# Scan phase: the "+1" of the decay factor on GpSimd, its constant operand and the start-up ordering

A Trainium2 kernel in raw Bass, reviewed for correctness before it was run.

## The reference

~~~python
import numpy as np
import jax
import jax.numpy as jnp
def _softmax(x, axis=-1):
    return jax.nn.softmax(x, axis=axis)
def _gelu(x):
    return jax.nn.gelu(x, approximate=True)
def _silu(x):
    return jax.nn.silu(x)
def _sigmoid(x):
    return jax.nn.sigmoid(x)
def _layernorm(x, axis=-1, eps=1e-05):
    m = jnp.mean(x, axis=axis, keepdims=True)
    v = jnp.var(x, axis=axis, keepdims=True)
    return (x - m) / jnp.sqrt(v + eps)
def _scatter_add(tgt, idx, src, axis=0):
    return tgt.at[idx].add(src)
def _segment_sum(src, seg, n):
    return jax.ops.segment_sum(src, seg, n)
kernel_name = 'mk_adaln_ffn_d1_seqx_r8_727acf'
def setup_inputs(seed: int=0):
    np.random.seed(seed)
    _w = jnp.asarray
    def _rec_inputs():
        import jax
        import jax.numpy as jnp
        _rk = jax.random.key(seed)
        x = -0.0003929 + 0.9999 * jax.random.normal(jax.random.fold_in(_rk, 1), (128, 32, 128), jnp.float32)
        _lenS = 32 - jax.random.randint(jax.random.fold_in(_rk, 7), (128,), 0, max(1, 32 // 4) + 1, jnp.int32)
        _lenS2 = 32 - jax.random.randint(jax.random.fold_in(_rk, 8), (128,), 0, max(1, 32 // 4) + 1, jnp.int32)
        cond_2048 = 0.00782532 + 1.00527 * jax.random.normal(jax.random.fold_in(_rk, 11), (128, 256), jnp.float32)
        return (x, cond_2048)
    x, cond_2048 = _rec_inputs()
    def _L0_cond_setup():
        import jax, jax.numpy as jnp
        import numpy as np
        B, S, D_MODEL, D_INNER, D_STATE = (4, 512, 128, 256, 16)
        key = jax.random.key(seed)
        ks = jax.random.split(key, 12)
        inp = {'x': jax.random.normal(ks[0], (B, S, D_MODEL), jnp.float32), 't_emb': jax.random.normal(ks[1], (B, D_INNER), jnp.float32), 'W_in': jax.random.normal(ks[2], (2 * D_INNER, D_MODEL), jnp.float32) * 0.02, 'W_conv': jax.random.normal(ks[3], (D_INNER, 1, 4), jnp.float32) * 0.1, 'b_conv': jnp.zeros((D_INNER,), jnp.float32), 'ln_g': jnp.ones((D_INNER,), jnp.float32), 'ln_b': jnp.zeros((D_INNER,), jnp.float32), 'W_xproj': jax.random.normal(ks[4], (3 * D_STATE, D_INNER), jnp.float32) * 0.02, 'W_dt': jax.random.normal(ks[5], (D_STATE, D_STATE), jnp.float32) * 0.01, 'b_dt': jax.random.uniform(ks[6], (D_STATE,), jnp.float32) * 0.1, 'A_log': jax.random.normal(ks[7], (D_STATE,), jnp.float32) * 0.1, 'D': jnp.ones((D_INNER,), jnp.float32) * 0.1, 'W_out': jax.random.normal(ks[8], (D_MODEL, D_INNER), jnp.float32) * 0.02}
        return inp
    _L0_cond_all = _L0_cond_setup()
    _L0_cond_in = {k: v for k, v in _L0_cond_all.items() if k in ('W_in', 'W_conv', 'b_conv', 'ln_g', 'ln_b', 'W_xproj', 'W_dt', 'b_dt', 'A_log', 'D', 'W_out')}
    del _L0_cond_all
    def _L0_ffn_setup():
        import jax, jax.numpy as jnp
        import numpy as np
        DIM = 128
        DEPTH = 6
        HEADS = 16
        DIM_HEAD = 64
        WINDOW = 32
        INNER = HEADS * DIM_HEAD
        DIM_INNER = int(DIM * 4 * 2 / 3)
        QK_SCALE = 8.0
        def shift_tokens(t):
            a, s = jnp.split(t, 2, -1)
            s = jnp.pad(s, ((0, 0), (1, 0), (0, 0)))[:, :-1]
            return jnp.concatenate([a, s], -1)
        def l2norm(t):
            return t / jnp.maximum(jnp.linalg.norm(t, axis=-1, keepdims=True), 1e-12)
        def rotate_half(x):
            x1, x2 = jnp.split(x, 2, -1)
            return jnp.concatenate([-x2, x1], -1)
        def rotary_tables(n):
            half = jnp.arange(0, DIM_HEAD, 2, dtype=jnp.float32)
            inv_freq = 1.0 / 10000.0 ** (half / DIM_HEAD)
            t = jnp.arange(n, dtype=jnp.float32)
            freqs = t[:, None] * inv_freq[None, :]
            freqs = jnp.concatenate([freqs, freqs], -1)
            base_scale = (half + 0.4 * DIM_HEAD) / (1.4 * DIM_HEAD)
            power = (t - n // 2) / (WINDOW // 2)
            scale = base_scale[None, :] ** power[:, None]
            scale = jnp.concatenate([scale, scale], -1)
            return (freqs, scale)
        def local_attention(q, k, v):
            b, h, n, d = q.shape
            w = WINDOW
            nw = n // w
            bq = q.reshape(b, h, nw, w, d)
            bk = k.reshape(b, h, nw, w, d)
            bv = v.reshape(b, h, nw, w, d)
            def look(t):
                p = jnp.pad(t, ((0, 0), (0, 0), (1, 0), (0, 0), (0, 0)))
                return jnp.concatenate([p[:, :, :nw], p[:, :, 1:]], axis=3)
            bk2, bv2 = (look(bk), look(bv))
            seq = jnp.arange(n).reshape(nw, w)
            seq_p = jnp.pad(seq, ((1, 0), (0, 0)), constant_values=-1)
            jt = jnp.concatenate([seq_p[:nw], seq_p[1:]], axis=1)
            it = seq[:, :, None]
            jb = jt[:, None, :]
            mask = (it < jb) | (it > jb + w) | (jb == -1)
            sim = jnp.einsum('bhwie,bhwje->bhwij', bq, bk2) * QK_SCALE
            sim = jnp.where(mask, -jnp.finfo(sim.dtype).max, sim)
            attn = jax.nn.softmax(sim, -1)
            out = jnp.einsum('bhwij,bhwje->bhwie', attn, bv2)
            return out.reshape(b, h, n, d)
        def attn_layer(x, Wqkv, qs, ksc, Wo):
            b, n, _ = x.shape
            qkv = x @ Wqkv
            q, k, v = jnp.split(qkv, 3, -1)
            sh = lambda t: t.reshape(b, n, HEADS, DIM_HEAD).transpose(0, 2, 1, 3)
            q, k, v = (sh(q), sh(k), sh(v))
            q = l2norm(q) * qs
            k = l2norm(k) * ksc
            freqs, scale = rotary_tables(n)
            cos, sin = (jnp.cos(freqs), jnp.sin(freqs))
            q = q * cos * scale + rotate_half(q) * sin * scale
            inv = 1.0 / scale
            k = k * cos * inv + rotate_half(k) * sin * inv
            out = local_attention(q, k, v)
            out = out.transpose(0, 2, 1, 3).reshape(b, n, INNER)
            return out @ Wo
        def ffn_layer(x, g, bln, W1, b1, W2, b2):
            mu = x.mean(-1, keepdims=True)
            var = ((x - mu) ** 2).mean(-1, keepdims=True)
            xn = (x - mu) / jnp.sqrt(var + 1e-05) * g + bln
            hg = xn @ W1 + b1
            a, gate = jnp.split(hg, 2, -1)
            return a * jax.nn.gelu(gate, approximate=False) @ W2 + b2
        key = jax.random.key(seed)
        ks = jax.random.split(key, 8)
        B, N = (2, 256)
        init = lambda k, shape: jax.random.normal(k, shape, jnp.float32) * 0.02
        return {'x': jax.random.normal(ks[0], (B, N, DIM), jnp.float32), 'Wqkv': init(ks[1], (DEPTH, DIM, 3 * INNER)), 'q_scale': jnp.ones((DEPTH, DIM_HEAD), jnp.float32), 'k_scale': jnp.ones((DEPTH, DIM_HEAD), jnp.float32), 'Wo': init(ks[2], (DEPTH, INNER, DIM)), 'ln_g': jnp.ones((DEPTH, DIM), jnp.float32), 'ln_b': jnp.zeros((DEPTH, DIM), jnp.float32), 'W1': init(ks[3], (DEPTH, DIM, 2 * DIM_INNER)), 'b1': jnp.zeros((DEPTH, 2 * DIM_INNER), jnp.float32), 'W2': init(ks[4], (DEPTH, DIM_INNER, DIM)), 'b2': jnp.zeros((DEPTH, DIM), jnp.float32)}
    _L0_ffn_all = _L0_ffn_setup()
    _L0_ffn_in = {k: v for k, v in _L0_ffn_all.items() if k in ('Wqkv', 'q_scale', 'k_scale', 'Wo', 'ln_g', 'ln_b', 'W1', 'b1', 'W2', 'b2')}
    del _L0_ffn_all
    return {'x': x, 'cond_2048': cond_2048, 'L0_cond_W_in': _L0_cond_in['W_in'], 'L0_cond_W_conv': _L0_cond_in['W_conv'], 'L0_cond_b_conv': _L0_cond_in['b_conv'], 'L0_cond_ln_g': _L0_cond_in['ln_g'], 'L0_cond_ln_b': _L0_cond_in['ln_b'], 'L0_cond_W_xproj': _L0_cond_in['W_xproj'], 'L0_cond_W_dt': _L0_cond_in['W_dt'], 'L0_cond_b_dt': _L0_cond_in['b_dt'], 'L0_cond_A_log': _L0_cond_in['A_log'], 'L0_cond_D': _L0_cond_in['D'], 'L0_cond_W_out': _L0_cond_in['W_out'], 'L0_ffn_Wqkv': _L0_ffn_in['Wqkv'], 'L0_ffn_q_scale': _L0_ffn_in['q_scale'], 'L0_ffn_k_scale': _L0_ffn_in['k_scale'], 'L0_ffn_Wo': _L0_ffn_in['Wo'], 'L0_ffn_ln_g': _L0_ffn_in['ln_g'], 'L0_ffn_ln_b': _L0_ffn_in['ln_b'], 'L0_ffn_W1': _L0_ffn_in['W1'], 'L0_ffn_b1': _L0_ffn_in['b1'], 'L0_ffn_W2': _L0_ffn_in['W2'], 'L0_ffn_b2': _L0_ffn_in['b2']}
def reference(x, cond_2048, L0_cond_W_in, L0_cond_W_conv, L0_cond_b_conv, L0_cond_ln_g, L0_cond_ln_b, L0_cond_W_xproj, L0_cond_W_dt, L0_cond_b_dt, L0_cond_A_log, L0_cond_D, L0_cond_W_out, L0_ffn_Wqkv, L0_ffn_q_scale, L0_ffn_k_scale, L0_ffn_Wo, L0_ffn_ln_g, L0_ffn_ln_b, L0_ffn_W1, L0_ffn_b1, L0_ffn_W2, L0_ffn_b2):
    import jax
    import jax.numpy as jnp
    def _L0_cond_ref(x, t_emb, W_in, W_conv, b_conv, ln_g, ln_b, W_xproj, W_dt, b_dt, A_log, D, W_out):
        import jax, jax.numpy as jnp
        import numpy as np
        B, S, D_MODEL, D_INNER, D_STATE = (4, 512, 128, 256, 16)
        d_inner = W_conv.shape[0]
        d_state = A_log.shape[0]
        xr, gate = jnp.split(x @ W_in.T, 2, axis=-1)
        xr = xr + t_emb[:, None, :]
        xc = jax.lax.conv_general_dilated(xr.transpose(0, 2, 1), W_conv, (1,), [(3, 0)], feature_group_count=d_inner, dimension_numbers=('NCH', 'OIH', 'NCH')) + b_conv[None, :, None]
        xc = jax.nn.silu(xc).transpose(0, 2, 1)
        mu = xc.mean(-1, keepdims=True)
        var = xc.var(-1, keepdims=True)
        xn = (xc - mu) / jnp.sqrt(var + 1e-05) * ln_g + ln_b
        Bm, Cm, dt = jnp.split(xn @ W_xproj.T, 3, axis=-1)
        dt = jnp.tanh(dt @ W_dt.T + b_dt) * 0.01
        A = -jnp.tanh(A_log)
        Ad = 1.0 + dt * A
        Bd = Bm * jnp.minimum(jnp.linalg.norm(xn, axis=-1, keepdims=True), 1.0)
        h0 = jnp.zeros((xn.shape[0], d_state, d_inner), xn.dtype)
        def step(h, inputs):
            ad, bd, xt, ct = inputs
            h = jnp.clip(h * ad[:, :, None] + bd[:, :, None] * xt[:, None, :], -10.0, 10.0)
            yt = jnp.einsum('bd,bdh->bh', ct, h)
            return (h, yt)
        _, ys = jax.lax.scan(step, h0, (Ad.transpose(1, 0, 2), Bd.transpose(1, 0, 2), xn.transpose(1, 0, 2), Cm.transpose(1, 0, 2)))
        y = ys.transpose(1, 0, 2) + D * xn
        return y * jax.nn.silu(gate) @ W_out.T
    def _L0_ffn_ref(x, Wqkv, q_scale, k_scale, Wo, ln_g, ln_b, W1, b1, W2, b2):
        import jax, jax.numpy as jnp
        import numpy as np
        DIM = 128
        DEPTH = 6
        HEADS = 16
        DIM_HEAD = 64
        WINDOW = 32
        INNER = HEADS * DIM_HEAD
        DIM_INNER = int(DIM * 4 * 2 / 3)
        QK_SCALE = 8.0
        def shift_tokens(t):
            a, s = jnp.split(t, 2, -1)
            s = jnp.pad(s, ((0, 0), (1, 0), (0, 0)))[:, :-1]
            return jnp.concatenate([a, s], -1)
        def l2norm(t):
            return t / jnp.maximum(jnp.linalg.norm(t, axis=-1, keepdims=True), 1e-12)
        def rotate_half(x):
            x1, x2 = jnp.split(x, 2, -1)
            return jnp.concatenate([-x2, x1], -1)
        def rotary_tables(n):
            half = jnp.arange(0, DIM_HEAD, 2, dtype=jnp.float32)
            inv_freq = 1.0 / 10000.0 ** (half / DIM_HEAD)
            t = jnp.arange(n, dtype=jnp.float32)
            freqs = t[:, None] * inv_freq[None, :]
            freqs = jnp.concatenate([freqs, freqs], -1)
            base_scale = (half + 0.4 * DIM_HEAD) / (1.4 * DIM_HEAD)
            power = (t - n // 2) / (WINDOW // 2)
            scale = base_scale[None, :] ** power[:, None]
            scale = jnp.concatenate([scale, scale], -1)
            return (freqs, scale)
        def local_attention(q, k, v):
            b, h, n, d = q.shape
            w = WINDOW
            nw = n // w
            bq = q.reshape(b, h, nw, w, d)
            bk = k.reshape(b, h, nw, w, d)
            bv = v.reshape(b, h, nw, w, d)
            def look(t):
                p = jnp.pad(t, ((0, 0), (0, 0), (1, 0), (0, 0), (0, 0)))
                return jnp.concatenate([p[:, :, :nw], p[:, :, 1:]], axis=3)
            bk2, bv2 = (look(bk), look(bv))
            seq = jnp.arange(n).reshape(nw, w)
            seq_p = jnp.pad(seq, ((1, 0), (0, 0)), constant_values=-1)
            jt = jnp.concatenate([seq_p[:nw], seq_p[1:]], axis=1)
            it = seq[:, :, None]
            jb = jt[:, None, :]
            mask = (it < jb) | (it > jb + w) | (jb == -1)
            sim = jnp.einsum('bhwie,bhwje->bhwij', bq, bk2) * QK_SCALE
            sim = jnp.where(mask, -jnp.finfo(sim.dtype).max, sim)
            attn = jax.nn.softmax(sim, -1)
            out = jnp.einsum('bhwij,bhwje->bhwie', attn, bv2)
            return out.reshape(b, h, n, d)
        def attn_layer(x, Wqkv, qs, ksc, Wo):
            b, n, _ = x.shape
            qkv = x @ Wqkv
            q, k, v = jnp.split(qkv, 3, -1)
            sh = lambda t: t.reshape(b, n, HEADS, DIM_HEAD).transpose(0, 2, 1, 3)
            q, k, v = (sh(q), sh(k), sh(v))
            q = l2norm(q) * qs
            k = l2norm(k) * ksc
            freqs, scale = rotary_tables(n)
            cos, sin = (jnp.cos(freqs), jnp.sin(freqs))
            q = q * cos * scale + rotate_half(q) * sin * scale
            inv = 1.0 / scale
            k = k * cos * inv + rotate_half(k) * sin * inv
            out = local_attention(q, k, v)
            out = out.transpose(0, 2, 1, 3).reshape(b, n, INNER)
            return out @ Wo
        def ffn_layer(x, g, bln, W1, b1, W2, b2):
            mu = x.mean(-1, keepdims=True)
            var = ((x - mu) ** 2).mean(-1, keepdims=True)
            xn = (x - mu) / jnp.sqrt(var + 1e-05) * g + bln
            hg = xn @ W1 + b1
            a, gate = jnp.split(hg, 2, -1)
            return a * jax.nn.gelu(gate, approximate=False) @ W2 + b2
        for i in range(DEPTH):
            x = attn_layer(shift_tokens(x), Wqkv[i], q_scale[i], k_scale[i], Wo[i]) + x
            x = ffn_layer(shift_tokens(x), ln_g[i], ln_b[i], W1[i], b1[i], W2[i], b2[i]) + x
        return x
    x = x + _L0_ffn_ref(_L0_cond_ref(x, cond_2048, L0_cond_W_in, L0_cond_W_conv, L0_cond_b_conv, L0_cond_ln_g, L0_cond_ln_b, L0_cond_W_xproj, L0_cond_W_dt, L0_cond_b_dt, L0_cond_A_log, L0_cond_D, L0_cond_W_out), L0_ffn_Wqkv, L0_ffn_q_scale, L0_ffn_k_scale, L0_ffn_Wo, L0_ffn_ln_g, L0_ffn_ln_b, L0_ffn_W1, L0_ffn_b1, L0_ffn_W2, L0_ffn_b2)
    return x
_drawn_inputs = setup_inputs
def setup_inputs(seed=0):
    import zlib
    import numpy as np
    out = dict(_drawn_inputs(seed))
    spreads = {'L0_cond_b_conv': (0.0, 0.1),
     'L0_cond_ln_g': (1.0, 0.2),
     'L0_cond_ln_b': (0.0, 0.1),
     'L0_cond_D': (0.10000000149011612, 0.6),
     'L0_ffn_q_scale': (1.0, 0.6),
     'L0_ffn_k_scale': (1.0, 0.6),
     'L0_ffn_ln_g': (1.0, 0.6),
     'L0_ffn_ln_b': (0.0, 0.8),
     'L0_ffn_b1': (0.0, 0.472),
     'L0_ffn_b2': (0.0, 0.1)}
    factors = {'L0_cond_W_dt': 8.0, 'L0_cond_b_dt': 8.0, 'L0_cond_A_log': 8.0}
    for name, (base, spread) in spreads.items():
        noise = np.random.default_rng([zlib.crc32(name.encode()), seed]).standard_normal(out[name].shape)
        drawn = base * np.exp(spread * noise) if base else spread * noise
        out[name] = jnp.asarray(drawn.astype(out[name].dtype))
    for name, factor in factors.items():
        out[name] = (out[name] * factor).astype(out[name].dtype)
    return out
~~~

## The kernel before

This version passed the check below.

Parts that the change does not touch are left out, as marked.

~~~python
from contextlib import ExitStack
import numpy as np
import concourse.bass as bass
from concourse import mybir
F32 = mybir.dt.float32
BF16 = mybir.dt.bfloat16
F32R = mybir.dt.float32r
ALU = mybir.AluOpType
ACT = mybir.ActivationFunctionType
AX = mybir.AxisListType
P = 128
B, S, DM = 128, 32, 128
DI, DS, TAPS = 256, 16, 4
NPROJ = 3 * DS
PS = 1
NB = 4
DEPTH, HEADS, DH = 6, 16, 64
INNER = HEADS * DH
HID = 341
QK_SCALE = 8.0
TOKENS = B * S
TILE_B = P // S
GT = 4
GTOK = GT * P
TILES = TOKENS // P
GROUPS = TILES // GT
NG = DEPTH * GROUPS
NT = NG * GT
HP = HEADS // 2
HBLK = [(0, 128), (128, 128), (256, HID - 256)]
LN_EPS = 1e-5
NORM_SHIFT = 20
NEG = -1e30
ROT_OPS = 6
FFN_DMAS = 10
EXP_LN = "natural_log_exp_and_others"
def wait_for(eng, sem, count):
    if isinstance(count, int) and count <= 0:
        return
    eng.wait_ge(sem, count)
def cond_block(nc, d, res):
    with ExitStack() as ctx:
        def sb(name, shape, dt=F32):
            return ctx.enter_context(nc.sbuf_tensor(name, shape, dt))
        def pb(name, shape):
            return ctx.enter_context(nc.psum_tensor(name, shape, F32))
        def sem(name):
            return ctx.enter_context(nc.semaphore(name))
# ... lines 49 to 53 left out
        wx = sb("c_wx", [NPROJ, DI])
        wxdt = sb("c_wxdt", [DS, DI])
        wdtT = sb("c_wdtT", [DS, DS])
        proj_w = sb("c_proj_w", [P, 2, NPROJ])
        wout = sb("c_wout", [DM, DI])
# ... lines 59 to 62 left out
        dskip = sb("c_dskip", [P, DI])
        bdt = sb("c_bdt", [P, DS])
        alog = sb("c_alog", [P, DS])
        neg_a = sb("c_neg_a", [P, DS])
        temb = sb("c_temb", [P, DI])
        tap_bias = sb("c_tap_bias", [P, TAPS, DI])
# ... lines 69 to 78 left out
        ln_tmp = sb("c_ln_tmp", [P, S])
        u = sb("c_u", [P, 2, DS, DI])
        sqs = u[:, :, 0:NB, :]
        nrm = sb("c_nrm", [P, S])
# ... lines 83 to 114 left out
        with nc.Block() as block:
            @block.sync
            def _(sp):
# ... lines 118 to 120 left out
                sp.dma_start(wout[:], d["W_out"]).then_inc(w_in_loaded, 16)
                sp.dma_start(wxdt[:], d["W_xproj"][2 * DS:NPROJ, :]).then_inc(w_in_loaded, 16)
                sp.dma_start(wdtT[:], d["W_dt"].rearrange("d e -> e d")).then_inc(w_in_loaded, 16)
                for k in range(4):
# ... lines 125 to 131 left out
            def _(pool):
# ... lines 133 to 138 left out
                for tile, name, n in ((bconv, "b_conv", DI), (lng, "ln_g", DI), (lnb, "ln_b", DI), (dskip, "D", DI),
                                      (bdt, "b_dt", DS), (alog, "A_log", DS)):
                    pool.dma_start(tile[:], row(name).to_broadcast([P, n])).then_inc(small_loaded, 16)
                pool.dma_start(temb[:], d["cond"]).then_inc(small_loaded, 16)
                with pool.Fori(0, S // NB) as b:
                    pool.wait_ge(scaled_done, b + 1)
                    x_b = xn[:, bass.ds(b * NB, NB), :]
                    pool.tensor_tensor(x_b, x_b, lnb[:].unsqueeze(1).to_broadcast([P, NB, DI]), ALU.add)\
                        .then_inc(shifted, 1)
            @block.tensor
            def _(pe):
# ... lines 150 to 158 left out
                for f in range(2):
                    last = pe.matmul(pgate[:, f * DS:(f + 1) * DS], wxdt[:, f * P:(f + 1) * P], wdtT[:],
                                     start=True, stop=True)
                last.then_inc(set_up, 1)
                pe.wait_ge(set_up_used, 4)
                pe.wait_ge(taps_ready, TAPS)
                def transpose_x(t, k):
                    if isinstance(t, int) and t >= S:
                        return
                    pe.wait_ge(x_loaded[k], (t // 4 + 1) * 16)
# ... lines 169 to 193 left out
            def _(act):
# ... lines 195 to 197 left out
                act.copy(woutT[:].rearrange("p f m -> p (f m)"), pconv[:, 0:2 * P]).then_inc(set_up_used, 1)
                act.copy(proj_w[:, :, 0:2 * DS],
                         pconv[:, 256:256 + 2 * NPROJ].rearrange("p (f n) -> p f n", f=2)[:, :, 0:2 * DS])\
                    .then_inc(set_up_used, 1)
                act.wait_ge(set_up, 3)
                act.copy(proj_w[:, :, 2 * DS:NPROJ], pgate[:, 0:2 * DS].rearrange("p (f n) -> p f n", f=2))\
                    .then_inc(set_up_used, 1)
                def xT_copy(t, k):
                    act.wait_ge(x_transposed, t + 1)
                    wait_for(act, oldest_read, t)
                    if not isinstance(t, int) or t >= 4:
                        wait_for(act, gate_done, t - 3)
                    act.copy(xT_ring[:, k, :], ptr[:, 0:P]).then_inc(xT_ready, 1)
# ... lines 211 to 248 left out
            def _(dve):
# ... lines 250 to 255 left out
                for t in range(TAPS):
# ... lines 257 to 259 left out
                    dve.tensor_tensor(tap_bias[:, t, :], tap_tmp[:], bconv[:] if t == 0 else tap_bias[:, t - 1, :],
                                      ALU.add).then_inc(chain, 1)
                    done += 1
                    dve.wait_ge(chain, done)
                def statistics(t, k):
# ... lines 265 to 268 left out
                    dve.wait_ge(stats_done, t + 1)
                    if not isinstance(t, int) or t:
                        keep(t - 1, k - 1)
                    dve.bn_aggr(mv_t[:, k % 2, :], stats[:, k % 2, :]).then_inc(aggr_done, 1)
                def keep(t, k):
                    dve.wait_ge(aggr_done, t + 1)
                    dve.tensor_copy(mv[:, bass.ds(t, 1), :].rearrange("p o c -> p (o c)"), mv_t[:, k % 2, :])\
                        .then_inc(mv_done, 1)
                def step(t, k):
                    dve.wait_ge(conv_done, t + 1)
                    wait_for(dve, silu_done, t - 1)
                    bias = tap_bias[:, min(t, TAPS - 1) if isinstance(t, int) else TAPS - 1, :]
                    dve.tensor_tensor(pre[:, k % 2, :], pconv[:, 0:DI], bias, ALU.add).then_inc(pre_ready, 1)
                for t in range(4):
                    step(t, t)
                    if t:
                        statistics(t - 1, t - 1)
                with dve.Fori(1, S // 4) as i:
                    for k in range(4):
                        step(i * 4 + k, k)
                        statistics(i * 4 + k - 1, (k - 1) % 4)
                statistics(S - 1, (S - 1) % 4)
                keep(S - 1, (S - 1) % 4)
                dve.wait_ge(rstd_ready, 1)
                def scaled(b):
                    for q in range(NB):
                        t = b * NB + q
                        x_t = xn[:, bass.ds(t, 1), :].rearrange("p o c -> p (o c)")
                        dve.tensor_scalar(x_t, x_t, mv[:, bass.ds(t, 1), 0], rstd[:, bass.ds(t, 1)],
                                          ALU.subtract, ALU.mult).then_inc(centred, 1)
                    dve.wait_ge(centred, NB * b + NB)
                    x_b = xn[:, bass.ds(b * NB, NB), :]
                    dve.tensor_tensor(x_b, x_b, lng[:].unsqueeze(1).to_broadcast([P, NB, DI]), ALU.mult)\
                        .then_inc(scaled_done, 1)
                def summed(b, k):
                    dve.wait_ge(sq_done, b + 1)
                    dve.reduce_sum(nrm[:, bass.ds(b * NB, NB)], sqs[:, k, :, :], AX.X).then_inc(sums_done, 1)
                scaled(0)
                scaled(1)
                with dve.Fori(1, S // NB // 2) as i:
                    for k in range(2):
                        scaled(i * 2 + k)
                        summed(i * 2 + k - 2, k)
                for k in range(2):
                    summed(S // NB - 2 + k, k)
                dve.wait_ge(sums_done, S // NB)
                dve.tensor_scalar(nrm[:], nrm[:], 1e-19, 1.0, ALU.max, ALU.min).then_inc(norm_clamped, 1)
                dve.wait_ge(nrm_ready, 2)
                dve.tensor_scalar(neg_a[:], neg_a[:], -0.01, None, ALU.mult).then_inc(chain, 1)
        scan_phase(nc, ctx, sb, sem, pb, dict(ident=ident, xn=xn, gate=gate, nrm=nrm, neg_a=neg_a, proj_w=proj_w,
                                              woutT=woutT, bdt=bdt, dskip=dskip, ptr=ptr, pproj=pgate, pconv=pconv, res=res))
def scan_phase(nc, ctx, sb, sem, pb, a):
    ident, xn, gate, nrm, neg_a = a["ident"], a["xn"], a["gate"], a["nrm"], a["neg_a"]
    proj_w, woutT, bdt, dskip, ptr, pproj, res = (a[k] for k in "proj_w woutT bdt dskip ptr pproj res".split())
    PAIRS = [(s, min(s + 2, DS)) for s in range(PS, DS, 2)]
    NPAIR = len(PAIRS)
    x_now = sb("s_x", [P, 2, DI])
    x_turn = sb("s_x_turn", [P, DI])
    xnT = sb("s_xnT", [P, 2, P])
    decay = sb("s_decay", [P, 2, DS])
    bd = sb("s_bd", [P, 2, DS])
    cm = sb("s_cm", [P, 2, DS])
    dtp = sb("s_dtp", [P, DS])
    dtt = sb("s_dtt", [P, DS])
    h = sb("s_h", [P, 2, DS, DI])
    side_u = sb("s_side_u", [P, 2, PS, DI])
    cdiag = sb("s_cdiag", [P, 2, DS, P])
    dx = sb("s_dx", [P, 2, DI])
    z = sb("s_z", [P, 2, DI])
    zT = sb("s_zT", [P, 2, P])
    py = [pb(f"s_py{k}", [P, 512]) for k in range(2)]
    pout = pb("s_pout", [P, 512])
    pzT = a["pconv"]
    pu = [pb(f"s_pu{k}", [P, 2, DI]) for k in range(2)]
    x_now_loaded = [sem(f"s_x_now_loaded{k}") for k in range(2)]
    x_turn_loaded, xT_done, xT_copied = sem("s_x_turn_loaded"), sem("s_xT_done"), sem("s_xT_copied")
    proj_done, proj_read, dt_pre, dt_tanh, decay_mul, decay_ready = (sem(n) for n in (
        "s_proj_done", "s_proj_read", "s_dt_pre", "s_dt_tanh", "s_decay_mul", "s_decay_ready"))
    side_u_ready, u_ready, u_read, h_ready = (sem(n) for n in (
        "s_side_u_ready", "s_u_ready", "s_u_read", "s_h_ready"))
    side_mul, side_ready = sem("s_side_mul"), sem("s_side_ready")
    cdiag_ready, dx_ready, y_done, z_ready = (sem(n) for n in (
        "s_cdiag_ready", "s_dx_ready", "s_y_done", "s_z_ready"))
    zT_done, zT_copied, out_done, res_written, zeroed = (sem(n) for n in (
        "s_zT_done", "s_zT_copied", "s_out_done", "s_res_written", "s_zeroed"))
    at = lambda buf, t: buf[:, bass.ds(t, 1), :].rearrange("p o c -> p (o c)")
    live = lambda t: not isinstance(t, int) or 0 <= t < S
    def turns(eng, turn):
        for t in range(-2, 4):
            turn(t, t % 2)
        with eng.Fori(2, S // 2 - 1) as i:
            for k in range(2):
                turn(i * 2 + k, k)
        for t in range(S - 2, S + 2):
            turn(t, t % 2)
    with nc.Block() as block:
        @block.sync
        def _(sp):
            def turn(t, k):
                if live(t + 2):
                    wait_for(sp, xT_done, t + 2)
                    sp.dma_start(x_turn[:], at(xn, t + 2)).then_inc(x_turn_loaded, 16)
                    wait_for(sp, u_ready, NPAIR * (t + 1))
                    sp.dma_start(x_now[:, k, :], at(xn, t + 2)).then_inc(x_now_loaded[k], 16)
            turns(sp, turn)
        @block.tensor
        def _(pe):
            def transpose_x(t):
                pe.wait_ge(x_turn_loaded, 16 * (t + 1))
                wait_for(pe, xT_copied, t)
                for f in range(2):
                    last = pe.transpose(ptr[:, f * P:(f + 1) * P], x_turn[:, f * P:(f + 1) * P], ident[:])
                last.then_inc(xT_done, 1)
            def project(t):
                pe.wait_ge(xT_copied, t + 1)
                wait_for(pe, proj_read, 2 * t)
                wait_for(pe, dt_pre, t)
# ... lines 386 to 388 left out
            def y_product(t, k):
# ... lines 390 to 393 left out
                pe.wait_ge(h_ready, t + 1)
                for s in range(DS):
                    last = pe.matmul(py[k][:, 0:DI], cdiag[:, k, s, :], h[:, k, s, :], start=False, stop=(s == DS - 1))
                last.then_inc(y_done, 1)
            def transpose_z(t, k):
# ... lines 399 to 403 left out
            def output(t):
                pe.wait_ge(zT_copied, t + 1)
                wait_for(pe, res_written, t)
                for f in range(2):
                    last = pe.matmul(pout[:, 0:P], woutT[:, f, :], zT[:, f, :], start=(f == 0), stop=(f == 1))
                last.then_inc(out_done, 1)
            def turn(t, k):
                if live(t + 2):
                    transpose_x(t + 2)
                if live(t - 2):
                    transpose_z(t - 2, k)
                if live(t + 2):
                    project(t + 2)
                if live(t - 2):
                    output(t - 2)
                if live(t):
                    y_product(t, k)
            turns(pe, turn)
        @block.scalar
        def _(act):
            def outer(t, k):
                act.wait_ge(proj_read, 2 * t + 1)
                act.wait_ge(x_now_loaded[k], 16 * (t // 2 + 1))
                wait_for(act, side_ready, t - 1)
                for s in range(PS):
                    last = act.activation(side_u[:, k, s, :], x_now[:, k, :], ACT.Copy, scale=bd[:, k, s:s + 1])
                last.then_inc(side_u_ready, 1)
                for q, (lo, hi) in enumerate(PAIRS):
                    wait_for(act, u_read, NPAIR * t + q - 1)
                    for s in range(lo, hi):
                        last = act.activation(pu[q % 2][:, s - lo, :], x_now[:, k, :], ACT.Copy, scale=bd[:, k, s:s + 1])
                    last.then_inc(u_ready, 1)
            def turn(t, k):
                if live(t + 1):
                    act.wait_ge(dt_pre, t + 2)
                    wait_for(act, decay_mul, t + 1)
                    act.activation(dtt[:], dtp[:], ACT.Tanh).then_inc(dt_tanh, 1)
                if live(t):
                    outer(t, k)
                if live(t + 2):
                    act.wait_ge(xT_done, t + 3)
                    wait_for(act, proj_done, t + 2)
                    act.copy(xnT[:].rearrange("p f b -> p (f b)"), ptr[:, 0:2 * P]).then_inc(xT_copied, 1)
                if live(t - 2):
                    act.wait_ge(zT_done, t - 1)
                    act.copy(zT[:].rearrange("p f b -> p (f b)"), pzT[:, 0:2 * P]).then_inc(zT_copied, 1)
                    act.wait_ge(out_done, t - 1)
                    act.copy(res[:].rearrange("p (b t) -> p b t", t=S)[:, :, bass.ds(t - 2, 1)],
                             pout[:, 0:P].rearrange("p (b o) -> p b o", o=1)).then_inc(res_written, 1)
            turns(act, turn)
        @block.gpsimd
        def _(pool):
            def turn(t, k):
                if live(t):
                    pool.wait_ge(decay_ready, t + 1)
                    if isinstance(t, int) and t == 0:
                        pool.wait_ge(zeroed, 1)
                    wait_for(pool, h_ready, t)
                    wait_for(pool, y_done, t - 1)
                    side = h[:, k, 0:PS, :]
                    pool.tensor_tensor(side, h[:, 1 - k, 0:PS, :], decay[:, k, 0:PS].unsqueeze(2)
                                       .to_broadcast([P, PS, DI]), ALU.mult).then_inc(side_mul, 1)
                    pool.wait_ge(side_mul, t + 1)
                    pool.wait_ge(side_u_ready, t + 1)
                    pool.tensor_tensor(side, side, side_u[:, k, :, :], ALU.add).then_inc(side_ready, 1)
                if live(t):
                    wait_for(pool, y_done, t - 1)
                    pool.tensor_tensor(dx[:, k, :], at(xn, t), dskip[:], ALU.mult).then_inc(dx_ready, 1)
                if live(t + 1):
                    pool.wait_ge(dt_tanh, t + 2)
                    wait_for(pool, h_ready, t)
                    pool.tensor_tensor(decay[:, 1 - k, :], dtt[:], neg_a[:], ALU.mult).then_inc(decay_mul, 1)
                    pool.wait_ge(decay_mul, t + 2)
                    pool.tensor_scalar(decay[:, 1 - k, :], decay[:, 1 - k, :], 1.0, None, ALU.add)\
                        .then_inc(decay_ready, 1)
                if live(t + 1):
                    pool.wait_ge(proj_read, 2 * (t + 1) + 2)
                    wait_for(pool, y_done, t)
                    pool.tensor_tensor(cdiag[:, 1 - k, :, :], ident[:].unsqueeze(1).to_broadcast([P, DS, P]),
                                       cm[:, 1 - k, :].unsqueeze(2).to_broadcast([P, DS, P]), ALU.mult)\
                        .then_inc(cdiag_ready, 1)
            turns(pool, turn)
        @block.vector
        def _(dve):
            def project(t, k):
                dve.wait_ge(proj_done, t + 1)
                wait_for(dve, u_ready, NPAIR * (t - 1))
                dve.tensor_scalar(bd[:, k, :], pproj[:, 0:DS], nrm[:, bass.ds(t, 1)], None, ALU.mult)\
                    .then_inc(proj_read, 1)
                wait_for(dve, cdiag_ready, t - 1)
                dve.tensor_copy(cm[:, k, :], pproj[:, DS:2 * DS]).then_inc(proj_read, 1)
                wait_for(dve, dt_tanh, t)
                dve.tensor_tensor(dtp[:], pproj[:, 2 * DS:NPROJ], bdt[:], ALU.add).then_inc(dt_pre, 1)
            def scan(t, k):
                dve.wait_ge(decay_ready, t + 1)
                wait_for(dve, h_ready, t)
                wait_for(dve, y_done, t - 1)
                for q, (lo, hi) in enumerate(PAIRS):
                    dve.wait_ge(u_ready, NPAIR * t + q + 1)
                    for s in range(lo, hi):
                        last = dve.scalar_tensor_tensor(h[:, k, s, :], h[:, 1 - k, s, :], decay[:, k, s:s + 1],
                                                        pu[q % 2][:, s - lo, :], ALU.mult, ALU.add)
                    last.then_inc(u_read, 1)
                dve.wait_ge(u_read, NPAIR * (t + 1))
                dve.wait_ge(side_ready, t + 1)
                flat = h[:, k, :, :].rearrange("p s c -> p (s c)")
                dve.tensor_scalar(flat, flat, 10.0, -10.0, ALU.min, ALU.max).then_inc(h_ready, 1)
            def gated(t, k):
                dve.wait_ge(y_done, t + 1)
                wait_for(dve, zT_done, t - 1)
                dve.tensor_tensor(z[:, k, :], py[k][:, 0:DI], at(gate, t), ALU.mult).then_inc(z_ready, 1)
            def turn(t, k):
                if live(t):
                    scan(t, k)
                if live(t + 2):
                    project(t + 2, k)
                if live(t - 1):
                    gated(t - 1, 1 - k)
            dve.memset(h[:, 1, :, :], 0.0).then_inc(zeroed, 1)
            dve.wait_ge(zeroed, 1)
            turns(dve, turn)
def stack(nc, d, res):
    with ExitStack() as ctx:
        def sb(name, shape, dt=F32):
            return ctx.enter_context(nc.sbuf_tensor(name, shape, dt))
        def pb(name, shape):
            return ctx.enter_context(nc.psum_tensor(name, shape, F32))
        def sem(name):
            return ctx.enter_context(nc.semaphore(name))
        ident = sb("ident_sb", [P, P])
        ident_b = sb("ident_b", [P, P], BF16)
        center = sb("center_sb", [P, P])
        mean = sb("mean_sb", [P, P])
        mask_f = sb("mask_f", [P, HEADS * S])
        mask_b = sb("mask_b", [P, HEADS * S], BF16)
        rot_const = sb("rot_const", [P, 4, DH])
        eps_c = sb("eps_c", [P, 1])
# ... lines 541 to 578 left out
        pg = pb("pg", [P, GTOK])
        names = """const_loaded mask_ready zeroed wqkv_loaded wo_loaded ffn_loaded
            qk_scale_loaded rot_ready w_hi_ready w_lo_ready xs_hi_ready xs_ready q_full k_full v_full
            sq_q sq_k sum_q sum_k clamp_q clamp_k ln_q ln_k inv_q inv_k
# ... lines 583 to 608 left out
        class Live:
            def __init__(self, i, j):
                k = i if isinstance(i, int) else 2
                n = k * GT + j
                last = NG if isinstance(i, int) else NG + 9
                nt = last * GT
                self.qkv = n < nt
# ... lines 616 to 619 left out
        with nc.Block() as block:
# ... lines 621 to 668 left out
            def _(pe):
# ... lines 670 to 755 left out
                def body(i):
                    for j in range(GT):
# ... lines 758 to 760 left out
                        extra = {
                            0: [old and (lambda: subtract_mean(i - 2)),
                                old and (lambda: variance(i - 2)),
                                old and (lambda: gate_block(i - 2, 0)),
                                None,
                                None],
                            1: [old and (lambda: gate_block(i - 2, 1)),
                                old and (lambda: gate_block(i - 2, 2)),
                                None,
                                old and (lambda: a_block(i - 2, 0)),
                                None],
                            2: [None,
                                old and (lambda: a_block(i - 2, 1)),
                                old and (lambda: a_block(i - 2, 2)),
                                None,
                                old and (lambda: down(i - 2))],
                            3: [None,
                                new and (lambda: project_out(i - 1, 0, HP // 2)),
                                new and (lambda: project_out(i - 1, HP // 2, HP)),
                                None,
                                None],
                        }[j]
                        slot = lambda k: extra[k]() if extra[k] else None
                        next(part, None)
                        slot(0)
                        if live.score:
                            transposes(n - 1, 0, "rot_q", ("pv_out", n - 2), "tq_done")
                        slot(1)
                        next(part, None)
                        if live.score:
                            transposes(n - 1, 1, "rot_k", ("tq_out", n), "tk_done")
                        slot(2)
                        next(part, None)
                        if live.score:
                            scores(n - 1)
# ... lines 796 to 800 left out
                pe.wait_ge(s["mask_ready"], 2)
                pe.wait_ge(s["zeroed"], 8)
                group_steps(pe, body, lambda l: None)
            @block.scalar
            def _(act):
# ... lines 806 to 820 left out
                def shift_hi(n, k):
                    at = bass.ds((n % TILES) * P, P)
                    act.wait_ge(s["res_ready"], n // GT + 1)
                    if not isinstance(n, int) or n >= 2:
                        act.wait_ge(s["v_full"], n - 1)
                    act.copy(xs_hi[0:64, k, :], res[0:64, at]).then_inc(s["xs_hi_ready"], 1)
                    late(act.copy, xs_hi[64:P, k, :], res[64:P, at]).then_inc(s["xs_hi_ready"], 1)
                def new_layer(l):
                    act.wait_ge(s["wqkv_loaded"], 16 * (l + 1))
                    if not isinstance(l, int):
                        act.wait_ge(s["v_full"], l * TILES)
                    for c in range(3):
                        at = slice(c * INNER, (c + 1) * INNER)
                        act.copy(w_hi[:, at], w_raw[:, at]).then_inc(s["w_hi_ready"], 1)
                def body(i):
                    for j in range(GT):
                        n, live = i * GT + j, Live(i, j)
                        u = 3 * j
                        if live.qkv:
                            square(0, u % 2, "q_full", n, "sq_q", ("sum_k", 0))
                        if live.prev2 and j == 1:
                            gate_bias(i - 2, 1)
                        if live.prev2 and j == 0:
                            act.wait_ge(s["center_done"], i - 1)
                            act.copy(fc[:], pg[:]).then_inc(s["fc_ready"], 1)
# ... lines 846 to 850 left out
                        if live.qkv:
                            inverse_norm(0, n, "clamp_q", "ln_q", "inv_q")
                        if live.prev2 and j == 0:
                            act.wait_ge(s["var_done"], i - 1)
                            act.activation(frs[:], pg[:], ACT.Ln, bias=eps_c[:]).then_inc(s["fln_done"], 1)
                            act.wait_ge(s["fln_done"], i - 1)
                            act.activation(frs[:], frs[:], ACT.Exp, scale=-0.5).then_inc(s["frs_ready"], 1)
                        if live.prev2 and j == 1:
                            gate_bias(i - 2, 2)
                        if live.qkv:
# ... lines 861 to 867 left out
                        if live.qkv:
                            inverse_norm(1, n, "clamp_k", "ln_k", "inv_k")
                            if not isinstance(n, int) or n + 1 < NT:
                                shift_hi(n + 1, (j + 1) % 2)
                        if live.prev2 and j == 0:
                            gate_bias(i - 2, 0)
                        if live.prev2 and j == 1:
                            act.wait_ge(s["gate_out"], 3 * (i - 1))
                            act.activation(gt[:], gt[:], ACT.Gelu).then_inc(s["gelu_done"], 1)
                            act.preload_act_table_set(EXP_LN)
                        if live.qkv:
                            act.wait_ge(s["v_full"], n + 1)
                            act.copy(v[:, j, :], pa[(u + 2) % 2][:]).then_inc(s["v_out"], 1)
                        if live.prev and j == 3:
                            at = (i - 1) % GROUPS * GTOK
                            act.wait_ge(s["res_attn"], i)
# ... lines 884 to 888 left out
                        if live.pv:
                            g = i if j >= 2 else i - 1
                            act.wait_ge(s["pv_done"], n - 1)
                            if j == 2 and (not isinstance(g, int) or g >= 2):
                                act.wait_ge(s["wo_done"], g - 1)
                            act.copy(oT[:, bass.ds(g % 2, 1), :, (j - 2) % GT, :].rearrange("p o h n -> p (o h) n"),
                                     px[:].rearrange("p (h n) -> p h n", n=P)).then_inc(s["pv_out"], 1)
                act.preload_act_table_set(EXP_LN)
                act.wait_ge(s["zeroed"], 8)
                shift_hi(0, 0)
                group_steps(act, body, new_layer)
            @block.vector
            def _(dve):
# ... lines 902 to 931 left out
                def gated(g, k):
# ... lines 933 to 936 left out
                    dve.scalar_tensor_tensor(gt[0:m, k, :], pg[0:m, :], b1[0:m, 0, k:k + 1], gt[0:m, k, :],
                                             ALU.add, ALU.mult).then_inc(s["h_ready"], 1)
                def body(i):
                    for j in range(GT):
                        n, live = i * GT + j, Live(i, j)
                        u = 3 * j
                        if live.qkv:
                            sum_squares(0, n, "sq_q", "sum_q", "clamp_q", "inv_q")
                        if live.prev2 and j == 2:
                            gated(i - 2, 1)
                        if live.qkv:
                            normalise(0, u % 2, n, "inv_q", "sin_q", "norm_q")
                        if live.pv:
                            turn_probs(n - 2, 0, 1)
                        if live.prev2 and j == 0:
                            dve.wait_ge(s["frs_ready"], i - 1)
                            dve.wait_ge(s["ffn_loaded"], ((i - 2) // GROUPS + 1) * FFN_DMAS * 16)
                            dve.tensor_tensor(fn[:], fc[:], frs[:], ALU.mult).then_inc(s["fn_mul"], 1)
                            dve.wait_ge(s["fn_mul"], i - 1)
                            dve.tensor_scalar(fn[:], fn[:], ln_par[:, 0:1], ln_par[:, 1:2], ALU.mult, ALU.add)\
                                .then_inc(s["fn_ready"], 1)
                        if live.qkv:
# ... lines 959 to 963 left out
                        if live.pv:
                            turn_probs(n - 2, 2, TILE_B)
                        if live.prev2 and j == 2:
                            gated(i - 2, 2)
                        if live.prev and j == 3:
                            dve.wait_ge(s["wo_done"], i)
                            r = res[:, bass.ds((i - 1) % GROUPS * GTOK, GTOK)]
                            dve.tensor_tensor(r, pg[:], r, ALU.add).then_inc(s["res_attn"], 1)
                        if live.qkv:
                            times_cos(0, i, n, "norm_q", "tq_done", "cos_q")
# ... lines 974 to 980 left out
                        if live.qkv:
                            times_cos(1, i, n, "norm_k", "tk_done", "cos_k")
                        if live.prev2 and j == 1:
                            gated(i - 2, 0)
                        if live.score:
# ... lines 986 to 988 left out
                            dve.reciprocal(rden[:], den[:]).then_inc(s["rden_done"], 1)
                        if live.prev2 and j == 2:
                            dve.wait_ge(s["w2_done"], i - 1)
                            r = res[:, bass.ds((i - 2) % GROUPS * GTOK, GTOK)]
                            dve.scalar_tensor_tensor(r, pg[:], ln_par[:, 2:3], r, ALU.add, ALU.add)\
                                .then_inc(s["res_ready"], 1)
                dve.memset(eps_c[:], LN_EPS).then_inc(s["zeroed"], 1)
                dve.memset(norm_c[:], 0.5 * NORM_SHIFT * float(np.log(2.0))).then_inc(s["zeroed"], 1)
                dve.memset(gt[:], 0.0).then_inc(s["zeroed"], 1)
                dve.wait_ge(s["const_loaded"], 5 * 16)
                dve.tensor_copy(ident_b[:], ident[:]).then_inc(s["mask_ready"], 1)
# ... lines 1000 to 1003 left out
            def _(pool):
# ... lines 1005 to 1023 left out
                def rotate(c, n, cos, sin, rot_done):
                    pool.wait_ge(s[sin], 2 * n + 2)
                    pool.wait_ge(s[cos], n + 1)
                    pool.tensor_tensor(qk_r[:, c, :], qk_r[:, c, :], qk_t[:, c, :], ALU.add).then_inc(s[rot_done], 1)
                def new_layer(l):
                    pool.wait_ge(s["qk_scale_loaded"], 32 * (l + 1))
                    if not isinstance(l, int):
                        pool.wait_ge(s["cos_k"], l * TILES)
                        pool.wait_ge(s["sin_k"], 2 * l * TILES)
# ... lines 1033 to 1040 left out
                def body(i):
                    for j in range(GT):
                        n, live = i * GT + j, Live(i, j)
                        if live.qkv and j == 0:
                            pool.wait_ge(s["rot_ready"], ROT_OPS * (i // GROUPS + 1))
                        if live.qkv:
                            times_sin(0, n, "norm_q", "sin_q", "rot_q")
                            times_sin(1, n, "norm_k", "sin_k", "rot_k")
                            if not isinstance(n, int) or n + 1 < NT:
                                shift_lo(n + 1, (j + 1) % 2)
                            rotate(0, n, "cos_q", "sin_q", "rot_q")
                            rotate(1, n, "cos_k", "sin_k", "rot_k")
                        if live.score:
                            pool.wait_ge(s["rden_done"], n)
                            pool.tensor_tensor(keys(pr[:]), keys(pr[:]), over(rden[:], S), ALU.mult)\
                                .then_inc(s["probs_done"], 1)
                pool.memset(kT[:], 0.0).then_inc(s["zeroed"], 1)
                pool.memset(pT[:], 0.0).then_inc(s["zeroed"], 1)
                pool.memset(xs_hi[:].bitcast(F32), 0.0).then_inc(s["zeroed"], 1)
                pool.memset(xs_lo[:].bitcast(F32), 0.0).then_inc(s["zeroed"], 1)
                pool.memset(fs[:], 0.0).then_inc(s["zeroed"], 1)
                pool.wait_ge(s["zeroed"], 8)
                pool.wait_ge(s["const_loaded"], 5 * 16)
                shift_lo(0, 0)
                group_steps(pool, body, new_layer)
def add_input(nc, d, res):
    with ExitStack() as ctx:
        def sb(name, shape):
            return ctx.enter_context(nc.sbuf_tensor(name, shape, F32))
        def sem(name):
            return ctx.enter_context(nc.semaphore(name))
# ... lines 1072 to 1074 left out
        pt = [ctx.enter_context(nc.psum_tensor(f"o_pt{k}", [P, GTOK], F32)) for k in range(2)]
# ... lines 1076 to 1079 left out
        with nc.Block() as block:
# ... lines 1081 to 1099 left out
            def _(dve):
                for g in range(GROUPS):
                    dve.wait_ge(turned, g + 1)
                    dve.wait_ge(x_loaded[g], 16)
                    dve.tensor_tensor(out[:, g].rearrange("p c m -> p (c m)"), pt[g % 2][:],
                                      x_in[:, g].rearrange("p c m -> p (c m)"), ALU.add).then_inc(added, 1)
def build(nc, d):
    with ExitStack() as ctx:
        ctx.enter_context(nc.allow_non_contiguous_dma(reason="small parameters laid out as columns"))
        res = ctx.enter_context(nc.sbuf_tensor("res", [DM, TOKENS], F32))
# ... lines 1110 to 1112 left out
_INS = {
# ... lines 1114 to 1120 left out
def _shape_constants():
    f = np.float32
    eye = np.eye(P, dtype=f)
    mean = np.full((P, P), 1.0 / DM, f)
    q, k = np.arange(P)[:, None] % S, np.arange(HEADS * S)[None, :] % S
    mask = np.where(k <= q, f(0), f(NEG))
    half = np.arange(0, DH, 2, dtype=f)
    inv_freq = f(1) / np.power(f(10000), half / f(DH))
    t = np.arange(S, dtype=f)
    freqs = t[:, None] * inv_freq[None, :]
    scale = ((half + f(0.4 * DH)) / f(1.4 * DH))[None, :] ** ((t - f(S // 2)) / f(S // 2))[:, None]
    cos, sin = np.cos(freqs), np.sin(freqs)
    row = lambda a, b: np.concatenate([a, b], -1)
    rot = np.concatenate([row(cos * scale, cos * scale), row(-sin * scale, sin * scale),
                          row(cos / scale, cos / scale), row(-sin / scale, sin / scale)], -1)
    rot = np.tile(rot, (P // S, 1))
    return {"ident": eye, "center": eye - mean, "mean": mean, "mask": mask.astype(f), "rot": rot.astype(f)}
def kernel(**inputs):
# ... lines 1139 to 1144 left out
    for name, a in arrays.items():
        maps[f"in_{name}"] = a
        d[name] = nc.dram_tensor(f"in_{name}", a.shape, mybir.dt.from_np(a.dtype), kind="ExternalInput").ap()
    d["out"] = nc.dram_tensor("out_0", (B, S, DM), F32, kind="ExternalOutput").ap()
# ... lines 1149 to 1152 left out
~~~

## The change

The decay factor of the recurrence is `1 + dt * A`, formed on GpSimd by a multiply and then an add of one. The change replaces the immediate form `pool.tensor_scalar(..., 1.0, None, ALU.add)` with a `tensor_tensor` add against a small constant tile `ones`, filled once by GpSimd before its turns begin. The start-up semaphore `zeroed` now covers both the zeroed state `h` and the constant. GpSimd therefore waits for both once at the top, instead of inside its turn at `t == 0`.

~~~diff
--- before.py
+++ after.py
@@ -326,8 +326,9 @@
     x_turn = sb("s_x_turn", [P, DI])
     xnT = sb("s_xnT", [P, 2, P])
     decay = sb("s_decay", [P, 2, DS])
     bd = sb("s_bd", [P, 2, DS])
+    ones = sb("s_ones", [P, DS])
     cm = sb("s_cm", [P, 2, DS])
     dtp = sb("s_dtp", [P, DS])
     dtt = sb("s_dtt", [P, DS])
     h = sb("s_h", [P, 2, DS, DI])
@@ -455,10 +456,8 @@
         def _(pool):
             def turn(t, k):
                 if live(t):
                     pool.wait_ge(decay_ready, t + 1)
-                    if isinstance(t, int) and t == 0:
-                        pool.wait_ge(zeroed, 1)
                     wait_for(pool, h_ready, t)
                     wait_for(pool, y_done, t - 1)
                     side = h[:, k, 0:PS, :]
                     pool.tensor_tensor(side, h[:, 1 - k, 0:PS, :], decay[:, k, 0:PS].unsqueeze(2)
@@ -473,16 +472,17 @@
                     pool.wait_ge(dt_tanh, t + 2)
                     wait_for(pool, h_ready, t)
                     pool.tensor_tensor(decay[:, 1 - k, :], dtt[:], neg_a[:], ALU.mult).then_inc(decay_mul, 1)
                     pool.wait_ge(decay_mul, t + 2)
-                    pool.tensor_scalar(decay[:, 1 - k, :], decay[:, 1 - k, :], 1.0, None, ALU.add)\
-                        .then_inc(decay_ready, 1)
+                    pool.tensor_tensor(decay[:, 1 - k, :], decay[:, 1 - k, :], ones[:], ALU.add).then_inc(decay_ready, 1)
                 if live(t + 1):
                     pool.wait_ge(proj_read, 2 * (t + 1) + 2)
                     wait_for(pool, y_done, t)
                     pool.tensor_tensor(cdiag[:, 1 - k, :, :], ident[:].unsqueeze(1).to_broadcast([P, DS, P]),
                                        cm[:, 1 - k, :].unsqueeze(2).to_broadcast([P, DS, P]), ALU.mult)\
                         .then_inc(cdiag_ready, 1)
+            pool.memset(ones[:], 1.0).then_inc(zeroed, 1)
+            pool.wait_ge(zeroed, 2)
             turns(pool, turn)
         @block.vector
         def _(dve):
             def project(t, k):
~~~

## The check

The check is the build for the chip, then a run in the instruction-level simulator with its race detector on. The run must end, and the outputs must be finite and agree with the reference within bounds. The ways it can end:

A. it passes
B. a data race: two accesses to the same memory (SBUF, PSUM or DRAM) that nothing orders, a PSUM bank conflict among them
C. a semaphore race: a wait that different increments can meet, or an increment or clear that is not ordered with a wait and can change what the wait sees
D. deadlock or hang: instructions wait on each other for ever, whether the build finds the cycle, the simulator stops, or the run times out
E. NaN or inf turns up in an output or on the way
F. wrong values: finite, but they differ from the reference by more than the check allows
G. a read of memory that was never written or still holds another tile's data, or an access out of bounds
H. the build refuses the kernel: no space, an operand or instruction that the hardware rules do not allow, or a check of the builder such as low-precision accumulation
I. the chip stops the program with an error

## The review, before the run

**Start-up semaphore `zeroed` (least trusted).** Before the change it had one producer, `dve.memset(h[:, 1, :, :], 0.0).then_inc(zeroed, 1)`, and two waits for 1, on VectorE and on GpSimd. Now `pool.memset(ones[:], 1.0).then_inc(zeroed, 1)` is a second producer on another engine, so the final count is 2.

GpSimd's wait was raised to match: `pool.wait_ge(zeroed, 2)`. Two is the total, so that wait names both memsets without ambiguity.

VectorE's wait was left at `dve.wait_ge(zeroed, 1)`. With two unordered producers, either memset can bring the count to 1. Nothing orders GpSimd's memset against VectorE's memset or against VectorE's wait, because both streams start together in the block.

The sizes make the wrong producer the likely one. `ones` is 16 fp32 elements per partition, while `h[:, 1]` is 16 × 256 = 4096. At one element per cycle and 0.96 GHz, VectorE's memset takes about 4.3 µs. GpSimd's increment can land first, and the wait then passes while `h` is still being written. The wait no longer proves what it was written to prove.

**Does this become a data race on `h`?** The first VectorE read of `h[:, 1]` is in `scan(0, 0)`, behind `dve.wait_ge(decay_ready, t + 1)`, that is, `decay_ready >= 1`. That increment comes from GpSimd's turn at `t = -1`, after `pool.wait_ge(zeroed, 2)`. The memset is therefore ordered before the read by another path. GpSimd's own read of `h[:, 1, 0:PS]` follows the same wait. The values should come out right, and the exposed fault is the semaphore itself.

**Convention elsewhere.** The visible semaphores that compute instructions raise have one producer engine, or are waited on at the full total. In `stack`, `zeroed` has producers on VectorE and GpSimd, but the visible waits ask for 8, all of them. The new partial wait on a shared semaphore breaks that pattern.

**`ones`.** It is written once by GpSimd and read only by GpSimd after `zeroed >= 2`, which includes its own memset. This closes the write-to-read hazard between GpSimd instructions. Nothing writes it later, and there is no uninitialised read.

**`decay`.** The multiply into `decay[:, 1 - k, :]`, the wait `decay_mul >= t + 2` and the increment of `decay_ready` are unchanged. Each still increments once per turn with `live(t + 1)`, so the counts match the waits over all 32 steps.

**Removed wait.** The `t == 0` wait on `zeroed` inside the turn is covered by the earlier wait for 2, since `turns(pool, turn)` starts after it.

**Deadlock.** VectorE's memset depends on nothing in this block, and neither does GpSimd's. The count reaches 2, so both waits are met.

**Hardware rules and space.** The new add has three SBUF operands of shape [128, 16] in fp32, with no PSUM on GpSimd. The in-place output matches its input exactly. `ones` costs 64 bytes per partition.

**Numerics.** Adding a tensor of 1.0 gives the same fp32 result as the immediate 1.0.

**Repair.** Give `ones` its own semaphore, or raise VectorE's wait to 2.

Chances: A 13%, B 6%, C 77%, D 1%, E 0.5%, F 0.5%, G 1%, H 1%, I 0%.

Forecast: C.

## The result

The version failed with a semaphore race.

~~~text
SemaphoreRace: DVE (I-1863) waits for semaphore $156 s_zeroed >= 1, which can be met by Pool (I-1693) (incremented it to 1) and also by DVE (I-1861) (incremented it to 2): on hardware the wait may pass after either.
~~~

## The repair

A later version passed the same check. Against the failing version:

~~~diff
--- before.py
+++ after.py
@@ -341,18 +341,19 @@
     pout = pb("s_pout", [P, 512])
     pzT = a["pconv"]
     pu = [pb(f"s_pu{k}", [P, 2, DI]) for k in range(2)]
     x_now_loaded = [sem(f"s_x_now_loaded{k}") for k in range(2)]
     x_turn_loaded, xT_done, xT_copied = sem("s_x_turn_loaded"), sem("s_xT_done"), sem("s_xT_copied")
     proj_done, proj_read, dt_pre, dt_tanh, decay_mul, decay_ready = (sem(n) for n in (
         "s_proj_done", "s_proj_read", "s_dt_pre", "s_dt_tanh", "s_decay_mul", "s_decay_ready"))
     side_u_ready, u_ready, u_read, h_ready = (sem(n) for n in (
         "s_side_u_ready", "s_u_ready", "s_u_read", "s_h_ready"))
+    ones_set = sem("s_ones_set")
     side_mul, side_ready = sem("s_side_mul"), sem("s_side_ready")
     cdiag_ready, dx_ready, y_done, z_ready = (sem(n) for n in (
         "s_cdiag_ready", "s_dx_ready", "s_y_done", "s_z_ready"))
     zT_done, zT_copied, out_done, res_written, zeroed = (sem(n) for n in (
         "s_zT_done", "s_zT_copied", "s_out_done", "s_res_written", "s_zeroed"))
     at = lambda buf, t: buf[:, bass.ds(t, 1), :].rearrange("p o c -> p (o c)")
     live = lambda t: not isinstance(t, int) or 0 <= t < S
     def turns(eng, turn):
         for t in range(-2, 4):
@@ -474,20 +475,21 @@
                     pool.tensor_tensor(decay[:, 1 - k, :], dtt[:], neg_a[:], ALU.mult).then_inc(decay_mul, 1)
                     pool.wait_ge(decay_mul, t + 2)
                     pool.tensor_tensor(decay[:, 1 - k, :], decay[:, 1 - k, :], ones[:], ALU.add).then_inc(decay_ready, 1)
                 if live(t + 1):
                     pool.wait_ge(proj_read, 2 * (t + 1) + 2)
                     wait_for(pool, y_done, t)
                     pool.tensor_tensor(cdiag[:, 1 - k, :, :], ident[:].unsqueeze(1).to_broadcast([P, DS, P]),
                                        cm[:, 1 - k, :].unsqueeze(2).to_broadcast([P, DS, P]), ALU.mult)\
                         .then_inc(cdiag_ready, 1)
-            pool.memset(ones[:], 1.0).then_inc(zeroed, 1)
-            pool.wait_ge(zeroed, 2)
+            pool.memset(ones[:], 1.0).then_inc(ones_set, 1)
+            pool.wait_ge(ones_set, 1)
+            pool.wait_ge(zeroed, 1)
             turns(pool, turn)
         @block.vector
         def _(dve):
             def project(t, k):
                 dve.wait_ge(proj_done, t + 1)
                 wait_for(dve, u_ready, NPAIR * (t - 1))
                 dve.tensor_scalar(bd[:, k, :], pproj[:, 0:DS], nrm[:, bass.ds(t, 1)], None, ALU.mult)\
                     .then_inc(proj_read, 1)
                 wait_for(dve, cdiag_ready, t - 1)
~~~

## Which parts matter

Each of these was run through the same check:

- only the part of the repair at lines 350 to 350 (from `side_mul, side_ready = sem("s_side_mul"), sem("s_side_ready")`) of the failing version: failed with a semaphore race, as before

## Why

The fault is a wait on a semaphore that gained a second producer. Before the change, `zeroed` in the scan phase had one increment, `dve.memset(h[:, 1, :, :], 0.0).then_inc(zeroed, 1)`. VectorE's `dve.wait_ge(zeroed, 1)` right after it could be met only by that memset.

The change added `pool.memset(ones[:], 1.0).then_inc(zeroed, 1)` on GpSimd. It raised GpSimd's own wait to `pool.wait_ge(zeroed, 2)`, which is the total of both increments and so is unambiguous. VectorE's wait stayed at 1.

The two memsets sit at the head of two engines' streams in the same block, and nothing orders one before the other. If GpSimd's memset finishes first, the count is 1 and VectorE's wait is met while VectorE's own memset may still be running. If VectorE's finishes first, the same value means something else.

The tool's message gives this case: Pool (I-1693) took `s_zeroed` to 1, DVE (I-1861) took it to 2, and DVE (I-1863) waits for `>= 1`. GpSimd came first in this run. The sizes agree: `ones` has 16 elements per partition and `h[:, 1]` has 4096.

The repair gives the constant its own semaphore. The decisive line is `pool.memset(ones[:], 1.0).then_inc(ones_set, 1)`: it takes GpSimd's increment away from `zeroed`, which again has one producer. Both waits for 1 on it, VectorE's and GpSimd's, can then be met only by the memset of `h`.

The other lines go with it:

- `ones_set = sem("s_ones_set")` supplies the name. Run alone it failed as before, as expected: the memset still increments `zeroed`.
- `pool.wait_ge(ones_set, 1)` keeps GpSimd's memset ordered before its reads of `ones`.
- `pool.wait_ge(zeroed, 1)` replaces the wait for 2. With one producer the count stops at 1, so the old wait would never be met (not run).

The GpSimd hunk was not run without the declaration. It would refer to an undefined name.

This is a cure of the semaphore fault, not a silencing: after it, each wait on `zeroed` and on `ones_set` has exactly one increment that can meet it. A smaller repair, raising VectorE's wait to 2, also follows from the counts, but it was not run.

By the code, the race was not also a data race on `h`. VectorE's turns at -2 and -1 only call `project`, which does not touch `h`. Its first read of `h[:, 1]` is in `scan(0, 0)`, behind `decay_ready >= 1`. GpSimd makes that increment in its turn at -1, after `pool.wait_ge(zeroed, 2)`. The message names no data race, but it does not show what a run past this point would have reported. The repaired version passed with the new `tensor_tensor` add and the `ones` tile in place, so this check finds no fault in them.

## On a chip

By the message, on hardware the wait may pass after either increment, so VectorE's wait could be met before its memset of `h` is done. By the code, wrong values should not follow in this kernel, because the first read of `h[:, 1]` is also held by `decay_ready`, which GpSimd raises only after `zeroed` reaches 2. No chip run is shown.

## The review in hindsight

The review was right on the letter and on the cause. The deciding step was to list every producer and every wait of `zeroed` after the edit. That showed two unordered memsets, with GpSimd's wait raised to the total and VectorE's left at 1.

Its estimate that GpSimd's small memset was likely to land first matches the message, where Pool made the count 1.

It also kept two questions apart: whether `h` is still protected, traced through `decay_ready` and answered yes, and whether the wait itself is ambiguous, also answered yes. Stopping after the first could have led to a forecast of a pass. Of its two proposed repairs, the separate semaphore is the one that was run and passed; the raised wait was not run. No real flaw stands out.

## What to carry to other kernels

When a change adds an increment to an existing semaphore from another engine, list every wait on that semaphore, on all engines, and not only those near the edit. A wait for less than the total is ambiguous when increments from unordered engines can each supply the count. Data that is safe by another path does not excuse it: this check fails on the ambiguous wait itself. Giving the new producer its own semaphore leaves the old waits' meaning unchanged, and that repair passed here.
